# A change to a kernel

A Trainium2 kernel in raw Bass. Each change is traced through the code before it is run; then its result is given, and at the end why.

## The inputs

From the reference program:

~~~python
kernel_name = 'mk_adj_resnorm_d4_adj_r2_622e81'
~~~

The reference program's inputs, by name, type and shape:

~~~text
x: float32 [2048, 256]
adj: float32 [2048, 2048]
L0_gnn_W_stack: float32 [2, 256, 512]
L1_gnn_W: float32 [256, 256]
L2_gnn_W_neigh: float32 [256, 256]
L2_gnn_b_neigh: float32 [256]
L2_gnn_W_self: float32 [256, 256]
L2_gnn_b_self: float32 [256]
L3_gnn_W1: float32 [256, 128]
L3_gnn_b1: float32 [128]
L3_gnn_W2: float32 [128, 256]
L3_gnn_b2: float32 [256]
~~~

## The kernel

This version passes the check below. Parts that the changes do not touch are left out, as marked.

~~~python
from contextlib import ExitStack
import concourse.bass as bass
from concourse import mybir
F32 = mybir.dt.float32
F32R = mybir.dt.float32r
I32 = mybir.dt.int32
BF16 = mybir.dt.bfloat16
ALU = mybir.AluOpType
ACT = mybir.ActivationFunctionType
AX = mybir.AxisListType
P = 128
LN_EPS = 1e-5
DEG_EPS = 1e-5
SLOPE = 0.01
def before(b, u, n=1):
    for _ in range(n):
        b, u = (b, 0) if u else (b - 2, 1)
    return b, u
# ... lines 19 to 24 left out
        self.sem, self.base = sem, base
def ge(eng, signal, count):
    if isinstance(count, int) and count <= 0:
        return
    if isinstance(signal, Signal):
        eng.wait_ge(signal.sem, count + signal.base)
    else:
        eng.wait_ge(signal, count)
def alone(eng, passed):
    eng.sem_inc(passed, 1)
def adjacency_resnet(nc, x, adj, w_gat, w_gcn, w_neigh, b_neigh, w_self, b_self, w1, b1, w2, b2, out):
    N, D = x.shape
    NT = N // P
    KT = D // P
    CH = 512
    NCH = N // CH
    TPC = CH // P
# ... lines 42 to 47 stand in the diff
    x_all = x.rearrange("(t p) d -> p t d", p=P)
    adj_rows = adj.rearrange("(t p) n -> t p n", p=P)
# ... lines 50 to 57 left out
    with ctx:
        def sem(name):
            return ctx.enter_context(nc.semaphore(name))
        def sb(name, shape, dt=F32, scope=ctx):
            return scope.enter_context(nc.sbuf_tensor(name, shape, dt))
# ... lines 63 to 70 stand in the diff
        identr = sb("identr", [P, P], F32R)
        xt_h = [sb(f"xt_h{u}", [P, KT, P], F32R) for u in range(2)]
        xt_l = [sb(f"xt_l{u}", [P, KT, P], F32R) for u in range(2)]
        xs = [sb(f"xs{u}", [P, D]) for u in range(2)]
        tmp = sb("tmp", [P, D])
        zb = [sb(f"zb{u}", [P, D]) for u in range(2)]
# ... lines 77 to 79 left out
        dinv = sb("dinv", [P, NT])
        rdeg = sb("rdeg", [P, NT])
        norms = sb("norm_values", [P, 2, 8])
        stats = [norms[:, u, 0:6] for u in range(2)]
        mvt = [norms[:, u, 6:8] for u in range(2)]
        mv = sb("mv", [P, NT, 2])
# ... lines 86 to 104 left out
        weight.close()
# ... lines 106 to 112 stand in the diff
        wg_h = sb("wg_h", [P, KT, 2 * D], F32R, gat)
# ... lines 114 to 123 left out
        stat = [sb(f"stationary{u}", [P, N], F32R, gat) for u in range(2)]
# ... lines 125 to 135 left out
        pm = sb("pm", [P, NT, 2 * D], F32R)
        quick = ExitStack()
# ... lines 138 to 143 stand in the diff
        nat_all = sb("nat", [P, NCH, CH], F32, turned)
# ... lines 145 to 151 left out
        tb = [ctx.enter_context(nc.psum_tensor(f"tb{i}", [P, CH], F32)) for i in range(2)]
        ob0 = ctx.enter_context(nc.psum_tensor("ob0", [P, CH], F32))
        xb0 = ctx.enter_context(nc.psum_tensor("xb0", [P, CH], F32))
# ... lines 155 to 160 stand in the diff
        s_cst = sem("constants_ready")
# ... lines 162 to 185 left out
                def s(name, total):
                    return counter(f"gat_{name}", total)
# ... lines 188 to 224 left out
        G = [Gat(l) for l in range(LAYERS)]
        s_a16 = sem("adjacency_halves_stored")
        s_at = [sem(f"adjacency_turned_{r}") for r in range(RING)]
        s_conv = sem("adjacency_widened")
# ... lines 229 to 242 left out
        n_prj = sem("block1_projection")
        n_ph = sem("norm0_moving_hi")
        n_pl = sem("norm0_moving_lo")
        class Agg:
            def __init__(self, name, width, proj, norm, load_self, last):
                def s(what, total):
                    return counter(f"agg_{what}", total)
# ... lines 250 to 272 left out
                self.xtl = s("rows_lo", NT * bool(proj))
                self.prj = s("projection_done", NT * bool(proj))
# ... lines 275 to 288 stand in the diff
            bank = xb[t % 2] if isinstance(t, int) and t >= NT - 4 else xb0
            return bank[:, 0:D], bank[:, D:2 * D]
# ... lines 291 to 294 left out
        def unrolled(slot):
            for b in range(4, NT - 2, 2):
                slot(b, 0)
                slot(b, 1)
        block = ctx.enter_context(nc.Block())
        @block.sync
        def _(sp):
# ... lines 302 to 355 left out
            def turn_halves(t):
                sp.wait_ge(s_a16, 16 * NT)
                if t < RING - 1:
                    ge(sp, G[-1].prod, 4 * NCH + 1)
# ... lines 360 to 366 stand in the diff
                sp.dma_start(xs_rows[t], xs[u][:, :]).then_inc(n_out[u], 16)
# ... lines 368 to 371 left out
            with sp.Fori(2, NT // 2) as half:
                b = 2 * half
                for u in range(2):
# ... lines 375 to 382 stand in the diff
                ge(sp, C.tr, 4 * t + c - 3)
                sp.dma_start(nat[c], adj_rows[t][:, c * CH:(c + 1) * CH]).then_inc(C.nat[c].sem, 16)
            def stages(quick):
                for k, a in enumerate(aggs):
                    prev = aggs[k - 1] if k else None
                    if a.load_self:
                        ge(sp, prev.rout, 16 * NT)
                    if k == 0:
                        sp.wait_ge(n_prj, NT)
# ... lines 392 to 417 left out
                    def slot(b, u, fin=True):
# ... lines 419 to 422 left out
                            return
# ... lines 424 to 431 stand in the diff
                    slot(0, 1, fin=False)
# ... lines 433 to 445 left out
                    for u in range(2):
                        if a is C:
                            ge(sp, C.y, NT - 1 + u)
                            ge(sp, C.out[u], 16)
                            sp.dma_start(xres[u][:, :], xs_rows[u]).then_inc(Dg.xres[u].sem, 16)
                            ge(sp, C.rout, 16 * (u + 1))
                            sp.dma_start(rin[u][:, :], rs_rows[u]).then_inc(Dg.rin[u].sem, 16)
                        store(NT - 2, u)
                        store_self(NT - 2, u)
                for u in range(2):
                    ge(sp, F.out[u], 8 * NT)
# ... lines 457 to 464 stand in the diff
                    for c in range(NCH):
# ... lines 466 to 473 stand in the diff
            with sp.If(low > 0):
# ... lines 475 to 478 left out
        def _(pool):
# ... lines 480 to 486 left out
            nc.gpsimd.tensor_tensor(bsum[:, :], bsum[:, :], bs_raw, ALU.add).then_inc(s_bsum, 1)
            def widen(t):
                r = t % RING
# ... lines 490 to 501 stand in the diff
                    ge(pool, g.sc, 4 * t - 4)
# ... lines 503 to 518 left out
                def residual(b, u):
                    t = b + u
                    ge(pool, g.z, t + 1)
                    alone(pool, passed["gpsimd"])
                    nc.gpsimd.tensor_tensor(zb[u][:, :], zb[u][:, :], keep[:, t, :], ALU.add).then_inc(g.zx.sem, 1)
# ... lines 524 to 528 left out
                def slot(b, u, main=True, nxt=True, av=True, fin=True):
                    if fin:
                        keep_rows(*before(b, u, 2))
                    if nxt:
                        query(*after(b, u))
                    if main:
                        mask(b, u)
                    if av:
                        residual(*before(b, u))
# ... lines 538 to 545 left out
                    slot(b, 1)
# ... lines 547 to 554 stand in the diff
                t = b + u
                if a is not F:
                    ge(pool, a.r, t + 1)
                if a is Dg:
                    ge(pool, a.rin[u], 8 * b + 16)
                    nc.gpsimd.tensor_tensor(zb[u][:, :], zb[u][:, :], rin[u][:, :], ALU.add).then_inc(a.rb.sem, 1)
                elif a is E:
                    nc.gpsimd.tensor_tensor(zb[u][:, 0:HID], zb[u][:, 0:HID], bhid[:, :], ALU.add).then_inc(a.rb.sem, 1)
                else:
                    ge(pool, a.xres[u], 8 * b + 16)
                    nc.gpsimd.tensor_tensor(xres[u][:, :], xres[u][:, :], bout[:, :], ALU.add).then_inc(a.rb.sem, 1)
            def terms():
                pool.wait_ge(s_bt, 32)
                for a in (Dg, E, F):
                    with pool.Fori(0, NT // 2) as half:
# ... lines 570 to 580 stand in the diff
            with pool.If(low > 0):
# ... lines 582 to 585 left out
        def _(act):
            def copy(dst, src, **kw):
                return nc.scalar.activation(dst, src, ACT.Copy, **kw)
# ... lines 589 to 670 left out
                def lo_half(b, u):
                    t = b + u
                    ge(act, g.av, 4 * t + 4)
                    ge(act, g.rinv, t + 1)
                    ge(act, g.z, t)
                    copy(tmp[:, :], attention_bank(b, u)[:, D:2 * D], scale=rinv[u][:, :]).then_inc(g.tmp.sem, 1)
                def rows_hi(b, u):
                    if l < LAYERS - 1:
                        t = b + u
                        ge(act, g.xtr, t + 1)
                        alone(act, passed["scalar"])
                        copy(xtall_h[:, :, bass.ts(t, P)],
                             xb0[:, 0:D].rearrange("p (k i) -> p k i", k=KT)).then_inc(g.xth.sem, 1)
# ... lines 684 to 769 left out
            lo_half(NT - 2, 1)
# ... lines 771 to 783 stand in the diff
                        kt = a.proj[2]
                        ge(act, a.xtr, t + 1)
                        ge(act, a.prj, t - 1)
                        copy(xt_h[u][:, 0:kt, :], xb[u][:, 0:kt * P].rearrange("p (k i) -> p k i", k=kt))\
                            .then_inc(a.xth.sem, 1)
                def lo_half(b, u):
                    t = b + u
                    ge(act, a.mm, 4 * t + 4)
                    ge(act, a.r, t)
                    alone(act, passed["scalar"])
                    kw = {}
                    if a is C:
# ... lines 796 to 802 stand in the diff
                        ge(act, a.mv, t + 1)
                        nc.scalar.activation(sd[:, u:u + 1], mv[:, u, 1:2], ACT.Sqrt, bias=eps[:, :])\
                            .then_inc(a.sd.sem, 1)
                def keep_proj(b, u):
                    t = b + u
                    if a.proj and not a.last:
# ... lines 809 to 822 stand in the diff
                            ge(act, a.kept, n + 1)
                        ge(act, a.mm, n - 3)
                        alone(act, passed["scalar"])
                        copy(gringh[c], adjt[:, t, c * CH:(c + 1) * CH]).then_inc(a.ah.sem, 1)
                    def slot(b, u, main=True, nxt=True, ep=True, fin=True):
                        t = b + u
                        p, pp = before(b, u), before(b, u, 2)
# ... lines 830 to 860 left out
                    if a is F:
# ... lines 862 to 872 stand in the diff
                            rows_hi(*pp)
                        if a is not F and ep:
# ... lines 875 to 884 left out
                    if a.last:
                        slot(NT - 2, 1)
                        slot(NT, 0)
# ... lines 888 to 913 stand in the diff
                general()
# ... lines 915 to 917 left out
        def _(dve):
            dve.wait_ge(s_id, 2)
            nc.vector.tensor_copy(identr[:, :], ident[:, :]).then_inc(s_idr, 1)
            def rest(dst, v, h):
                return nc.vector.tensor_tensor(dst, v, h.bitcast(F32), ALU.subtract)
# ... lines 923 to 962 left out
            def layer(l, g, previous):
# ... lines 964 to 1064 left out
                def finish2(b, u):
# ... lines 1066 to 1068 left out
                    nc.vector.tensor_tensor(keep[:, t, :], keep[:, t, :], xres[u][:, :], ALU.add)\
                        .then_inc(g.rows.sem, 1)
                def finish3(b, u):
# ... lines 1072 to 1075 left out
                    nc.vector.bn_stats(stats[u][:, :], keep[:, t, :]).then_inc(g.stat.sem, 1)
                def finish4(b, u):
                    t = b + u
                    ge(dve, g.stat, t + 1)
# ... lines 1080 to 1085 stand in the diff
                    nc.vector.tensor_copy(mv[:, t, :], mvt[u][:, :]).then_inc(g.mv.sem, 1)
                def rows_lo(b, u):
                    if l < LAYERS - 1:
                        t = b + u
                        ge(dve, g.xth, t + 1)
                        cols = bass.ts(t, P)
                        rest(xtall_l[:, :, cols], xb0[:, 0:D].rearrange("p (k i) -> p k i", k=KT),
                             xtall_h[:, :, cols]).then_inc(g.xtl.sem, 1)
# ... lines 1094 to 1156 left out
                if l < LAYERS - 1:
# ... lines 1158 to 1161 left out
                    lo(NT - 2, 1, 3)
                    row_sum(NT - 2, 1)
# ... lines 1164 to 1174 stand in the diff
            lo(NT - 2, 1, 2)
            finish(NT - 2, 0)
# ... lines 1177 to 1191 left out
            scaled(NT - 2, 1)
# ... lines 1193 to 1210 stand in the diff
                        kt = a.proj[2]
                        ge(dve, a.xth, t + 1)
                        ge(dve, a.prj, t - 1)
                        rest(xt_l[u][:, 0:kt, :], xb[u][:, 0:kt * P].rearrange("p (k i) -> p k i", k=kt),
                             xt_h[u][:, 0:kt, :]).then_inc(a.xtl.sem, 1)
# ... lines 1216 to 1222 stand in the diff
                    if a in (C, Dg):
                        d = dinv if a is C else rdeg
                        nc.vector.scalar_tensor_tensor(dst, o, d[:, bass.ds(t, 1)], tmp[:, 0:w],
# ... lines 1226 to 1231 stand in the diff
                            dve.wait_ge(n_xtr, NT)
# ... lines 1233 to 1237 left out
                def residual(b, u):
                    with_residual(b, u)
                    if a.norm:
                        statistics(b, u)
# ... lines 1242 to 1248 stand in the diff
                    if not a.norm:
                        nc.vector.tensor_scalar(keep[:, t, 0:w], zb[u][:, 0:w], 0.0, None, ALU.max)\
                            .then_inc(a.new.sem, 1)
# ... lines 1252 to 1271 left out
                def norm(b, u):
                    if a.norm:
                        inverse(b, u)
                        normed(b, u)
# ... lines 1276 to 1279 left out
                def normed(b, u):
# ... lines 1281 to 1286 left out
                    nc.vector.tensor_scalar(xs[u][:, :], zb[u][:, :], mv[:, u, 0:1], rstd[:, u:u + 1],
                                            ALU.subtract, ALU.mult).then_inc(a.new.sem, 1)
                def self_term(b, u):
                    t = b + u
                    if a is C:
                        ge(dve, a.prj, t + 1)
                        ge(dve, a.pk, t + 1)
# ... lines 1294 to 1304 stand in the diff
                        ge(dve, a.mm, n - 3)
                        rest(gringl[c], adjt[:, t, c * CH:(c + 1) * CH], gringh[c]).then_inc(a.al.sem, 1)
                    def slot(b, u, main=True, nxt=True, ep=True, fin=True):
                        t = b + u
                        p, pp = before(b, u), before(b, u, 2)
# ... lines 1310 to 1342 left out
                    if a is F:
# ... lines 1344 to 1351 stand in the diff
                            total(*p)
                        if a is F:
                            y, z = before(b, u, 3), before(b, u, 4)
                            summed, ended = inside(*y, NT), inside(*z, NT)
# ... lines 1356 to 1363 left out
                            if ended:
                                normed(*z)
# ... lines 1366 to 1371 stand in the diff
                            residual(*p)
# ... lines 1373 to 1378 stand in the diff
                    unrolled(slot)
                    slot(NT - 2, 0)
                    if a.last:
                        slot(NT - 2, 1)
                        slot(NT, 0)
# ... lines 1384 to 1408 stand in the diff
                general()
# ... lines 1410 to 1412 left out
        def _(pe):
            def mm(o, l, r, start, stop):
                return nc.tensor.matmul(o, l, r, start=start, stop=stop)
# ... lines 1416 to 1537 left out
                def rows(b, u):
                    if l < LAYERS - 1:
                        t = b + u
                        ge(pe, g.new, t + 1)
                        ge(pe, g.xtl, t)
                        for k in range(KT):
                            last = nc.tensor.transpose(xb0[:, k * P:(k + 1) * P], xs[u][:, k * P:(k + 1) * P],
                                                       ident[:, :])
                        last.then_inc(g.xtr.sem, 1)
# ... lines 1547 to 1683 left out
            def general():
# ... lines 1685 to 1692 left out
                for k, a in enumerate(aggs):
# ... lines 1694 to 1708 left out
                    def slot(b, u, main=True, ep=True, fin=True):
                        for c in range(NCH):
                            if main:
                                main_sum(b, u, c)
                            if c == 1 and fin:
                                project(*before(b, u, 2))
                        if ep:
                            rows(*before(b, u))
# ... lines 1717 to 1722 left out
                    slot(NT - 2, 1)
# ... lines 1724 to 1798 stand in the diff
                exact()
# ... lines 1800 to 1819 left out
~~~

## The check

Each version is built for the chip and then run in the instruction-level simulator with its race detector on. The run must end, and the outputs must be finite and agree with the reference within bounds. A version can fail by a data race, a semaphore race, a deadlock, NaN or inf, wrong values, a read of memory that it has not written, or a refusal by the build. The simulator fills memory that was never written with NaN and refuses most reads of bytes that still belong to an earlier tile. The race detector takes semaphore waits and drains, with what follows from them, as order. Queue order serves between TensorE's matmuls and transposes, except in the row-tile case below; on another engine it does not order a compute instruction's write after an earlier compute instruction's read, whatever the distance. It also counts as data races, when nothing orders them, two engines on one PSUM bank and 32-partition quadrant, reads included; two matmuls from different row tiles of one tiling mode into one bank and quadrant; and two Pool instructions in which different Q7 cores both read or both write the same 16 partitions, the cores being counted from each operand's start partition. A wait on an engine's compute instruction covers its earlier compute instructions. Most reads of SBUF or PSUM bytes last written under another tensor's name are refused, padding included.

## Change 1, to the kernel above

~~~diff
--- before.py
+++ after.py
@@ -42,6 +42,7 @@
     LAYERS = w_gat.shape[0]
     AHEAD = NT // NCH
     RING = 4
+    QUARTERS = 4
     PIECES = [(q * TPC, (q + 1) * TPC) for q in range(NCH - 1)] + [(NT - TPC, NT - 2), (NT - 2, NT)]
     HID = w1.shape[1]
     x_rows = x.rearrange("(t p) d -> t p d", p=P)
@@ -63,8 +64,8 @@
         keep = sb("keep", [P, NT, D])
         w2h = sb("w2h", [P, KT, 2 * D], F32R)
         w2l = sb("w2l", [P, KT, 2 * D], F32R)
-        w3ah = sb("w3ah", [P, KT, HID], F32R)
-        w3al = sb("w3al", [P, KT, HID], F32R)
+        w3a = sb("w3a", [P, KT, 2 * HID], F32R)
+        w3ah, w3al = w3a[:, :, 0:HID], w3a[:, :, HID:2 * HID]
         w3bh = sb("w3bh", [P, D], F32R)
         w3bl = sb("w3bl", [P, D], F32R)
         ident = sb("ident", [P, P])
@@ -106,7 +107,7 @@
         rin = [sb(f"rin{u}", [P, D]) for u in range(2)]
         bout = sb("bout", [P, D])
         bhid = sb("bhid", [P, HID])
-        spare = sb("weight_end", [P, KT * D * 2 - 3 * D - HID])
+        part = sb("low_part", [P, KT * D * 2 - 3 * D - HID])
         gat = ExitStack()
         xtall_h = sb("xtall_h", [P, KT, N], F32R, gat)
         xtall_l = sb("xtall_l", [P, KT, N], F32R, gat)
@@ -138,6 +139,9 @@
         at16 = [sb(f"at16_{r}", [P, NT, P], BF16, quick) for r in range(RING)]
         adjr = sb("adjr", [P, NT, N], F32R, quick)
         quick.close()
+        moved = ExitStack()
+        pme = sb("pme", [P, NT, 2 * HID], F32R, moved)
+        moved.close()
         slow = ExitStack()
         adjt = sb("adjt", [P, NT, N], F32, slow)
         turned = ExitStack()
@@ -155,6 +159,8 @@
         ob = [ob0, scores[:, 0:CH]]
         xb = [xb0, scores[:, CH:2 * CH]]
         jb = [scores[:, 2 * CH:3 * CH], scores[:, 3 * CH:4 * CH]]
+        sums = [ob[0], ob[1], tb[0], tb[1]]
+        BANKS = len(sums)
         passed = {e: sem(f"waits_passed_{e}") for e in ("sync", "gpsimd", "scalar", "vector")}
         s_id = sem("identity_ready")
         s_idr = sem("identity_r_ready")
@@ -275,14 +281,18 @@
                 self.pk = s("projection_kept", NT * bool(proj))
                 self.rt = s("self_term_ready", NT * c)
                 self.rout = s("self_term_stored", 16 * NT * c)
-                self.ph = s("moving_hi", len(PIECES) * (not c))
-                self.pl = s("moving_lo", len(PIECES) * (not c))
+                self.ph = sem(f"agg_moving_hi_{name}")
+                self.pl = sem(f"agg_moving_lo_{name}")
         C = Agg("block1", D, (w2h, w2l, KT, 2 * D), True, False, False)
         Dg = Agg("block2", D, (w3ah, w3al, KT, HID), True, True, False)
         E = Agg("block3a", HID, None, False, False, False)
         F = Agg("block3b", HID, (w3bh, w3bl, 1, D), True, False, True)
         aggs = [C, Dg, E, F]
         s_bt = sem("block3_biases_loaded")
+        s_self = sem("self_loops_ready")
+        s_loop = sem("self_loops_added")
+        s_part = sem("block3_moving_low_parts")
+        s_emov = sem("block3_moving_ready")
         def attention_bank(b, u):
             return jb[1] if isinstance(b, int) and b + u == NT - 1 else ob0
         def n_banks(t):
@@ -360,7 +370,7 @@
                 elif t < RING:
                     ge(sp, G[-1].sc, 4 * NT)
                 else:
-                    sp.wait_ge(s_conv, t - RING + 1)
+                    sp.wait_ge(s_conv, QUARTERS * (t - RING + 1))
                 sp.dma_start_transpose(at16[t % RING][:, :, :], a16_rows[t]).then_inc(s_at[t % RING], 16)
             def store0(t, u):
                 sp.wait_ge(n_new, t + 1)
@@ -375,8 +385,14 @@
                     load(b, u)
                     store0(b + u - 4, u)
             turn_halves(RING - 1)
-            for t in range(NT - 4, NT):
-                store0(t, t % 2)
+            store0(NT - 4, 0)
+            store0(NT - 3, 1)
+            turn_halves(RING)
+            turn_halves(RING + 1)
+            store0(NT - 2, 0)
+            turn_halves(RING + 2)
+            turn_halves(RING + 3)
+            store0(NT - 1, 1)
             for u in range(2):
                 sp.wait_ge(n_out[u], 16 * NT // 2)
             def load_nat(t, c):
@@ -424,8 +440,8 @@
                         if fin:
                             store(*before(b, u, 2))
                         load_res(b, u)
-                        if quick and a is C and b + u + RING + 2 < NT:
-                            turn_halves(b + u + RING + 2)
+                        if quick and a is C and b + u + 2 * RING < NT:
+                            turn_halves(b + u + 2 * RING)
                         if fin:
                             store_self(*before(b, u, 2))
                     slot(0, 0, fin=False)
@@ -457,8 +473,8 @@
                 ge(sp, C.rout, 16 * NT)
             def general():
                 for r in range(RING):
-                    sp.wait_ge(s_at[r], 16)
-                sp.wait_ge(s_conv, 2)
+                    sp.wait_ge(s_at[r], 32)
+                sp.wait_ge(s_conv, QUARTERS * RING)
                 for c in range(NCH):
                     load_nat(0, c)
                 with sp.Fori(0, NT - 1) as q:
@@ -466,8 +482,6 @@
                         load_nat(q + 1, c)
                 stages(False)
             def exact():
-                for t in range(RING, RING + 2):
-                    turn_halves(t)
                 stages(True)
             sp.wait_ge(s_flag, 1)
             low = sp.value_load(anylow[0:1, 0:1])
@@ -490,12 +504,17 @@
                 pool.wait_ge(s_at[r], 16 * (t // RING + 1))
                 if t == 0:
                     ge(pool, G[-1].sc, 4 * NT)
-                if t == 2:
+                if t == 3:
+                    ge(pool, G[-1].q, NT)
+                if t == RING:
                     ge(pool, G[-1].av, 4 * NT)
                     ge(pool, G[-1].msk, 4 * NT)
                     ge(pool, G[-1].zx, NT)
-                nc.gpsimd.tensor_copy(adjr[:, t, :], at16[r][:, :, :].rearrange("p a i -> p (a i)"))\
-                    .then_inc(s_conv, 1)
+                    pool.wait_ge(n_pl, NT)
+                for q in range(QUARTERS):
+                    js = slice(q * NT // QUARTERS, (q + 1) * NT // QUARTERS)
+                    nc.gpsimd.tensor_copy(adjr[:, t, js.start * P:js.stop * P],
+                                          at16[r][:, js, :].rearrange("p a i -> p (a i)")).then_inc(s_conv, 1)
             for l, g in enumerate(G):
                 def query(b, u):
                     t = b + u
@@ -547,8 +566,8 @@
                 slot(NT - 2, 0)
                 slot(NT - 2, 1, nxt=False)
                 if l == LAYERS - 1:
-                    widen(0)
-                    widen(1)
+                    for t in range(RING):
+                        widen(t)
                 slot(NT, 0, main=False, nxt=False)
                 slot(NT, 1, main=False, nxt=False, av=False)
             def term(a, b, u):
@@ -570,11 +589,21 @@
                         b = 2 * half
                         term(a, b, 0)
                         term(a, b, 1)
+            def self_loop(t):
+                pool.wait_ge(n_pl, NT)
+                pool.wait_ge(n_prj, NT)
+                ge(pool, s_loop, t - 1)
+                nc.gpsimd.tensor_tensor(rin[t % 2][:, :], pm[:, t, 0:D].bitcast(F32), pm[:, t, D:2 * D].bitcast(F32),
+                                        ALU.add).then_inc(s_self, 1)
             def general():
                 terms()
             def exact():
-                for t in range(2, NT):
-                    widen(t)
+                for t in range(NT):
+                    self_loop(t)
+                    if t:
+                        widen_next = t + RING - 1
+                        if widen_next < NT:
+                            widen(widen_next)
                 terms()
             pool.wait_ge(s_flag, 1)
             low = pool.value_load(anylow[0:1, 0:1])
@@ -771,13 +800,18 @@
             n_deviation(NT - 1)
             n_hi(NT - 1, 1)
             n_moving(NT - 1, 1)
-            def parts(k, a):
+            def parts(k, a, quick):
                 w, prev = a.w, aggs[k - 1] if k else None
+                def bank(b, u):
+                    return sums[(b + u) % BANKS] if quick else ob[u]
                 def split(q):
                     js = slice(*PIECES[q])
-                    ge(act, prev.mm, 4 * (NT - 1) + min(q + 1, NCH))
+                    if quick and a is F:
+                        ge(act, Dg.mm, 4 * NT)
+                    else:
+                        ge(act, prev.mm, 4 * (NT - 1) + min(q + 1, NCH))
                     ge(act, prev.pk if prev.proj else prev.new, js.stop)
-                    copy(pm[:, js, 0:w], keep[:, js, 0:w]).then_inc(a.ph.sem, 1)
+                    copy(pm[:, js, 0:w], keep[:, js, 0:w]).then_inc(a.ph, 1)
                 def rows_hi(b, u):
                     t = b + u
                     if a.proj:
@@ -796,7 +830,7 @@
                         kw = {"scale": dinv[:, bass.ds(t, 1)]}
                     elif a is Dg:
                         kw = {"scale": rdeg[:, bass.ds(t, 1)]}
-                    copy(tmp[:, 0:w], ob[u][:, w:2 * w], **kw).then_inc(a.tmp.sem, 1)
+                    copy(tmp[:, 0:w], bank(b, u)[:, w:2 * w], **kw).then_inc(a.tmp.sem, 1)
                 def deviation(b, u):
                     t = b + u
                     if a.norm:
@@ -809,14 +843,18 @@
                         width = min(D, a.proj[3])
                         ge(act, a.prj, t + 1)
                         alone(act, passed["scalar"])
-                        copy(keep[:, t, 0:width], jb[u][:, 0:width]).then_inc(a.pk.sem, 1)
+                        if quick and a is Dg:
+                            act.wait_ge(s_conv, QUARTERS * NT)
+                            copy(pme[:, t, 0:HID], jb[u][:, 0:HID]).then_inc(a.pk.sem, 1)
+                        else:
+                            copy(keep[:, t, 0:width], jb[u][:, 0:width]).then_inc(a.pk.sem, 1)
                 return split, rows_hi, lo_half, deviation, keep_proj
             def general():
                 with act.Fori(0, NT) as q:
                     for c in range(NCH):
                         keep_adj(q, c)
                 for k, a in enumerate(aggs):
-                    split, rows_hi, lo_half, deviation, keep_proj = parts(k, a)
+                    split, rows_hi, lo_half, deviation, keep_proj = parts(k, a, False)
                     def hi(t, c):
                         n = 4 * t + c
                         if a is C:
@@ -862,11 +900,14 @@
                         slot(NT + 2, 0, main=False, nxt=False, ep=False, fin=False)
             def exact():
                 for k, a in enumerate(aggs):
-                    _, rows_hi, lo_half, deviation, keep_proj = parts(k, a)
+                    _, rows_hi, lo_half, deviation, keep_proj = parts(k, a, True)
+                    split = parts(k + 1, aggs[k + 1], True)[0] if not a.last else None
                     def slot(b, u, ep=True, fin=True):
                         p, pp = before(b, u), before(b, u, 2)
                         if ep:
                             lo_half(*p)
+                        if a is E and u and b % TPC == 0:
+                            split(b // TPC - 1)
                         if a is F and inside(*before(b, u, 4), NT):
                             deviation(*before(b, u, 4))
                         if fin:
@@ -888,26 +929,32 @@
                         slot(NT, 1, ep=False)
                         slot(NT + 2, 0, ep=False, fin=False)
                         slot(NT + 2, 1, ep=False, fin=False)
-                        continue
-                    lo_half(NT - 2, 0)
-                    split = parts(k + 1, aggs[k + 1])[0]
-                    split(0)
-                    rows_hi(NT - 4, 1)
-                    if a is C:
-                        split(1)
-                    deviation(NT - 2, 0)
-                    keep_proj(NT - 4, 1)
-                    if a is not C:
-                        split(1)
-                    lo_half(NT - 2, 1)
-                    rows_hi(NT - 2, 0)
-                    split(2)
-                    deviation(NT - 2, 1)
-                    keep_proj(NT - 2, 0)
-                    split(3)
-                    rows_hi(NT - 2, 1)
-                    keep_proj(NT - 2, 1)
-                    split(4)
+                    elif a is E:
+                        lo_half(NT - 2, 0)
+                        lo_half(NT - 2, 1)
+                        split(3)
+                        split(4)
+                    else:
+                        lo_half(NT - 2, 0)
+                        if a is C:
+                            split(0)
+                        rows_hi(NT - 4, 1)
+                        if a is C:
+                            split(1)
+                        deviation(NT - 2, 0)
+                        keep_proj(NT - 4, 1)
+                        lo_half(NT - 2, 1)
+                        rows_hi(NT - 2, 0)
+                        if a is C:
+                            split(2)
+                        deviation(NT - 2, 1)
+                        keep_proj(NT - 2, 0)
+                        if a is C:
+                            split(3)
+                        rows_hi(NT - 2, 1)
+                        keep_proj(NT - 2, 1)
+                        if a is C:
+                            split(4)
             act.wait_ge(s_flag, 1)
             low = act.value_load(anylow[0:1, 0:1])
             with act.If(low > 0):
@@ -1080,6 +1127,10 @@
                     ge(dve, g.mv, t - 1)
                     alone(dve, passed["vector"])
                     nc.vector.bn_aggr(mvt[u][:, :], stats[u][:, :]).then_inc(g.aggr.sem, 1)
+                def finish_last(b, u):
+                    t = b + u
+                    ge(dve, g.stat, t + 1)
+                    nc.vector.bn_aggr(mv[:, t, :], stats[u][:, :]).then_inc(g.mv.sem, 1)
                 def finish5(b, u):
                     t = b + u
                     ge(dve, g.aggr, t + 1)
@@ -1164,11 +1215,11 @@
                     scaled(NT - 2, 1)
                     degree(NT - 2, 1)
                     compare(NT - 2, 1)
-                return (finish, rows_lo), (lo, finish, finish2, finish3, finish4, finish5, row_sum, scaled)
+                return (finish, rows_lo), (lo, finish, finish2, finish3, finish4, finish5, finish_last, row_sum, scaled)
             last_layer = None
             for l, g in enumerate(G):
                 last_layer = layer(l, g, last_layer)
-            lo, finish, finish2, finish3, finish4, finish5, row_sum, scaled = last_layer[1]
+            lo, finish, finish2, finish3, finish4, finish5, finish_last, row_sum, scaled = last_layer[1]
             n_inverse(NT - 4)
             n_inverse(NT - 3)
             n_rows(NT - 4, 0)
@@ -1193,18 +1244,19 @@
             finish(NT - 2, 1)
             finish2(NT - 2, 1)
             finish3(NT - 2, 1)
-            finish4(NT - 2, 1)
-            finish5(NT - 2, 1)
+            finish_last(NT - 2, 1)
             n_inverse(NT - 1)
             n_rows(NT - 1, 1)
             n_lo(NT - 1, 1)
             n_moving(NT - 1, 1)
-            def parts(k, a):
+            def parts(k, a, quick):
                 w, prev = a.w, aggs[k - 1] if k else None
+                def bank(b, u):
+                    return sums[(b + u) % BANKS] if quick else ob[u]
                 def split(q):
                     js = slice(*PIECES[q])
                     ge(dve, a.ph, q + 1)
-                    rest(pm[:, js, w:2 * w], keep[:, js, 0:w], pm[:, js, 0:w]).then_inc(a.pl.sem, 1)
+                    rest(pm[:, js, w:2 * w], keep[:, js, 0:w], pm[:, js, 0:w]).then_inc(a.pl, 1)
                 def rows_lo(b, u):
                     t = b + u
                     if a.proj:
@@ -1216,7 +1268,7 @@
                 def total(b, u):
                     t = b + u
                     ge(dve, a.tmp, t + 1)
-                    dst, o = zb[u][:, 0:w], ob[u][:, 0:w]
+                    dst, o = zb[u][:, 0:w], bank(b, u)[:, 0:w]
                     if a is F:
                         ge(dve, a.xtr, t - 1)
                         dst = rin[u][:, 0:w]
@@ -1226,6 +1278,11 @@
                                                        ALU.mult, ALU.add).then_inc(a.r.sem, 1)
                     else:
                         nc.vector.tensor_tensor(dst, o, tmp[:, 0:w], ALU.add).then_inc(a.r.sem, 1)
+                    if quick and a is C:
+                        dve.wait_ge(s_self, t + 1)
+                        ge(dve, a.r, t + 1)
+                        nc.vector.scalar_tensor_tensor(zb[u][:, :], rin[u][:, :], dinv[:, bass.ds(t, 1)], zb[u][:, :],
+                                                       ALU.mult, ALU.add).then_inc(s_loop, 1)
                 def rows_free(b, u):
                     if isinstance(b, int) and b == 0:
                         if not k:
@@ -1242,7 +1299,9 @@
                         mean_variance(b, u)
                 def with_residual(b, u):
                     t = b + u
-                    if a is C:
+                    if a is C and quick:
+                        dve.wait_ge(s_loop, t + 1)
+                    elif a is C:
                         ge(dve, a.r, t + 1)
                     else:
                         ge(dve, a.rb, t + 1)
@@ -1294,11 +1353,20 @@
                         ge(dve, a.rout, 16 * t)
                         nc.vector.tensor_tensor(rst[:, :], jb[u][:, D:2 * D], bsum[:, :], ALU.add)\
                             .then_inc(a.rt.sem, 1)
-                steps = (with_residual, statistics, mean_variance, inverse, normed)
+                def moving_lo(b, u):
+                    t = b + u
+                    if quick and a is Dg:
+                        ge(dve, a.pk, t + 1)
+                        dve.wait_ge(s_emov, t)
+                        rest(part[:, :], jb[u][:, 0:HID], pme[:, t, 0:HID]).then_inc(s_part, 1)
+                        dve.wait_ge(s_part, t + 1)
+                        nc.vector.tensor_tensor(pme[:, t, HID:2 * HID], jb[u][:, HID:2 * HID], part[:, :], ALU.add)\
+                            .then_inc(s_emov, 1)
+                steps = (with_residual, statistics, mean_variance, inverse, normed, moving_lo)
                 return split, rows_lo, total, residual, norm, self_term, steps
             def general():
                 for k, a in enumerate(aggs):
-                    split, rows_lo, total, residual, norm, self_term, _ = parts(k, a)
+                    split, rows_lo, total, residual, norm, self_term, _ = parts(k, a, False)
                     def lo(t, c):
                         n = 4 * t + c
                         ge(dve, a.ah, n + 1)
@@ -1344,8 +1412,9 @@
                         slot(NT + 2, 0, main=False, nxt=False, ep=False, fin=False)
             def exact():
                 for k, a in enumerate(aggs):
-                    _, rows_lo, total, residual, norm, self_term, steps = parts(k, a)
-                    with_residual, statistics, mean_variance, inverse, normed = steps
+                    _, rows_lo, total, residual, norm, self_term, steps = parts(k, a, True)
+                    with_residual, statistics, mean_variance, inverse, normed, moving_lo = steps
+                    split = parts(k + 1, aggs[k + 1], True)[0] if not a.last else None
                     def slot(b, u, ep=True, fin=True):
                         p, pp = before(b, u), before(b, u, 2)
                         if ep:
@@ -1366,6 +1435,12 @@
                             if summed:
                                 mean_variance(*y)
                             return
+                        if a is E:
+                            if not u and b % TPC == 2 and b > 2:
+                                split(b // TPC - 1)
+                            if fin:
+                                residual(*pp)
+                            return
                         if fin:
                             rows_lo(*pp)
                         if ep:
@@ -1373,6 +1448,7 @@
                             norm(*p)
                         if fin:
                             self_term(*pp)
+                            moving_lo(*pp)
                     slot(0, 1, fin=False)
                     slot(2, 0)
                     slot(2, 1)
@@ -1384,25 +1460,40 @@
                         slot(NT, 1, ep=False)
                         slot(NT + 2, 0, ep=False, fin=False)
                         slot(NT + 2, 1, ep=False, fin=False)
-                        continue
-                    total(NT - 2, 0)
-                    split = parts(k + 1, aggs[k + 1])[0]
-                    rows_lo(NT - 4, 1)
-                    residual(NT - 2, 0)
-                    split(0)
-                    norm(NT - 2, 0)
-                    self_term(NT - 4, 1)
-                    split(1)
-                    total(NT - 2, 1)
-                    rows_lo(NT - 2, 0)
-                    residual(NT - 2, 1)
-                    norm(NT - 2, 1)
-                    split(2)
-                    self_term(NT - 2, 0)
-                    rows_lo(NT - 2, 1)
-                    split(3)
-                    self_term(NT - 2, 1)
-                    split(4)
+                    elif a is E:
+                        total(NT - 2, 0)
+                        residual(NT - 4, 1)
+                        total(NT - 2, 1)
+                        residual(NT - 2, 0)
+                        split(3)
+                        residual(NT - 2, 1)
+                        split(4)
+                    else:
+                        total(NT - 2, 0)
+                        rows_lo(NT - 4, 1)
+                        residual(NT - 2, 0)
+                        if a is C:
+                            split(0)
+                        norm(NT - 2, 0)
+                        self_term(NT - 4, 1)
+                        moving_lo(NT - 4, 1)
+                        if a is C:
+                            split(1)
+                        total(NT - 2, 1)
+                        rows_lo(NT - 2, 0)
+                        residual(NT - 2, 1)
+                        norm(NT - 2, 1)
+                        if a is C:
+                            split(2)
+                        self_term(NT - 2, 0)
+                        moving_lo(NT - 2, 0)
+                        if a is C:
+                            split(3)
+                        rows_lo(NT - 2, 1)
+                        self_term(NT - 2, 1)
+                        moving_lo(NT - 2, 1)
+                        if a is C:
+                            split(4)
             dve.wait_ge(s_flag, 1)
             low = dve.value_load(anylow[0:1, 0:1])
             with dve.If(low > 0):
@@ -1724,75 +1815,129 @@
                     slot(NT, 0, main=False)
                     slot(NT, 1, main=False, ep=False)
             def exact():
-                def main_sum(k, b, u, c, signals=1):
-                    a, t = aggs[k], b + u
+                def moving_ready(k, j):
+                    a = aggs[k]
+                    if a is C:
+                        pe.wait_ge(n_pl, j + 1)
+                    elif a is E:
+                        pe.wait_ge(s_emov, j + 1)
+                    elif j in [p[0] for p in PIECES]:
+                        pe.wait_ge(a.pl, [p[0] for p in PIECES].index(j) + 1)
+                def bank_free(k, t):
+                    if t >= BANKS:
+                        ge(pe, aggs[k].r, t - BANKS + 1)
+                    elif k:
+                        ge(pe, aggs[k - 1].r, NT - BANKS + 1 + t)
+                    elif t == 0:
+                        ge(pe, G[-1].z, NT - 1)
+                    elif t == 1:
+                        ge(pe, G[-1].ex, 4 * NT)
+                    else:
+                        ge(pe, G[-1].al, 4 * NT)
+                def sum_over(k, t, first, stop):
+                    a = aggs[k]
                     w = a.w
-                    parts(k, a)[0](b, u, c)
-                    if a is C and c == 0:
-                        pe.wait_ge(s_conv, t + 1)
-                    for q in range(TPC):
-                        j = c * TPC + q
-                        if a is C and t < 2 and j == NT - 1:
-                            pe.wait_ge(n_pl, NT)
-                        last = mm(ob[u][:, 0:2 * w], adjr[:, t, j * P:(j + 1) * P], pm[:, j, 0:2 * w], j == 0,
-                                  j == NT - 1 and a is not C)
-                        if TPC - signals <= q < TPC - 1:
-                            last.then_inc(a.mm.sem, 1)
-                    if c == NCH - 1 and a is C:
-                        last = mm(ob[u][:, 0:2 * w], identr[:, :], pm[:, t, :], False, True)
-                    if signals:
-                        last.then_inc(a.mm.sem, 1)
-                main_sum(0, 0, 0, 0)
-                main_sum(0, 0, 1, 0, signals=0)
-                main_sum(0, 0, 0, 1)
-                main_sum(0, 0, 1, 1, signals=0)
+                    moving = pme if a is E else pm
+                    for j in range(first, stop):
+                        if j == 0:
+                            bank_free(k, t)
+                            if a is C:
+                                pe.wait_ge(s_conv, QUARTERS * (t + 1))
+                        if t < BANKS:
+                            moving_ready(k, j)
+                        done = mm(sums[t % BANKS][:, 0:2 * w], adjr[:, t, j * P:(j + 1) * P], moving[:, j, 0:2 * w],
+                                  j == 0, j == NT - 1)
+                        if j >= NT - NCH:
+                            done.then_inc(a.mm.sem, 1)
+                def chunk(k, c, *tiles):
+                    for t in tiles:
+                        sum_over(k, t, c * TPC, (c + 1) * TPC)
+                def end_sums(k, first):
+                    for t in range(BANKS):
+                        sum_over(k, t, first, NT)
+                C_rows, C_project = parts(0, C)[1:]
+                D_rows, _ = parts(1, Dg)[1:]
+                F_rows, F_project = parts(3, F)[1:]
+                def D_project(b, u):
+                    t = b + u
+                    ge(pe, Dg.xtl, t + 1)
+                    if t < 2:
+                        ge(pe, C.pk, NT)
+                        ge(pe, C.rt, NT)
+                    pe.wait_ge(s_emov, t - 1) if t > 1 else None
+                    for h in range(KT):
+                        mm(jb[u][:, 0:2 * HID], xt_h[u][:, h, :], w3a[:, h, :], h == 0, False)
+                        last = mm(jb[u][:, 0:HID], xt_l[u][:, h, :], w3a[:, h, 0:HID], False, h == KT - 1)
+                    last.then_inc(Dg.prj.sem, 1)
+                def tile(t):
+                    return t // 2 * 2, t % 2
+                def body(k, rows, project):
+                    ended = iter([(step, i) for i in range(NT) for step in (rows, project)])
+                    def steps(n):
+                        for _ in range(n):
+                            step, i = next(ended)
+                            step(*tile(i))
+                    for t in range(BANKS, NT):
+                        for c in range(NCH):
+                            chunk(k, c, t)
+                            if project and (c % 2 == 0 or t in (BANKS + 4, BANKS + 6)):
+                                steps(1)
+                chunk(0, 0, 0, 1, 2, 3)
+                chunk(0, 1, 0, 1)
                 n_rows(NT - 1, 1)
-                main_sum(0, 0, 0, 2)
-                main_sum(0, 0, 1, 2, signals=0)
+                chunk(0, 1, 2, 3)
                 n_proj(NT - 1, 1)
-                main_sum(0, 0, 0, NCH - 1)
-                main_sum(0, 0, 1, NCH - 1, signals=NCH)
-                for k, a in enumerate(aggs):
-                    _, rows, project = parts(k, a)
-                    def slot(b, u, fin=True, late=False):
-                        if a is F and fin:
-                            rows(*before(b, u, 2))
-                        for c in range(NCH):
-                            main_sum(k, b, u, c)
-                            if late and u and c == 0:
-                                project(0, 0)
-                            if late and not u and c == NCH - 1:
-                                rows(0, 0)
-                            if late and u and c == 1:
-                                rows(0, 1)
-                            if late and u and c == NCH - 1:
-                                project(0, 1)
-                            if a is not F and c == 0 and fin:
-                                rows(*before(b, u, 2))
-                            if c == NCH - 2 and fin:
-                                project(*before(b, u, 2))
-                    slot(2, 0, fin=False, late=True)
-                    slot(2, 1, fin=False, late=True)
-                    unrolled(slot)
-                    slot(NT - 2, 0)
-                    slot(NT - 2, 1)
-                    if a.last:
-                        for u in range(2):
-                            rows(NT - 2, u)
-                            project(NT - 2, u)
-                        continue
-                    main_sum(k + 1, 0, 0, 0)
-                    rows(NT - 2, 0)
-                    main_sum(k + 1, 0, 0, 1)
-                    main_sum(k + 1, 0, 1, 0, signals=0)
-                    project(NT - 2, 0)
-                    main_sum(k + 1, 0, 1, 1, signals=0)
-                    rows(NT - 2, 1)
-                    main_sum(k + 1, 0, 0, 2)
-                    project(NT - 2, 1)
-                    main_sum(k + 1, 0, 1, 2, signals=0)
-                    main_sum(k + 1, 0, 0, NCH - 1)
-                    main_sum(k + 1, 0, 1, NCH - 1, signals=NCH)
+                chunk(0, 2, 0, 1, 2, 3)
+                end_sums(0, NT - NCH)
+                body(0, C_rows, C_project)
+                C_rows(NT - 2, 0)
+                chunk(1, 0, 0, 1)
+                C_project(NT - 2, 0)
+                chunk(1, 0, 2, 3)
+                chunk(1, 1, 0, 1)
+                C_rows(NT - 2, 1)
+                chunk(1, 1, 2, 3)
+                C_project(NT - 2, 1)
+                chunk(1, 2, 0, 1, 2, 3)
+                end_sums(1, NT - NCH)
+                body(1, D_rows, D_project)
+                D_rows(NT - 2, 0)
+                chunk(2, 0, 0, 1)
+                D_project(NT - 2, 0)
+                chunk(2, 0, 2, 3)
+                chunk(2, 1, 0, 1, 2, 3)
+                chunk(2, 2, 0, 1)
+                D_rows(NT - 2, 1)
+                chunk(2, 2, 2, 3)
+                for t in range(BANKS):
+                    sum_over(2, t, NT - 4, NT - 2)
+                D_project(NT - 2, 1)
+                for t in range(BANKS):
+                    sum_over(2, t, NT - 2, NT - 1)
+                end_sums(2, NT - 1)
+                body(2, None, None)
+                for c in range(NCH - 1):
+                    chunk(3, c, 0, 1, 2, 3)
+                for t in range(BANKS):
+                    sum_over(3, t, NT - 4, NT - 2)
+                end_sums(3, NT - 2)
+                for t in range(BANKS, NT):
+                    first = t - BANKS if t < BANKS + 2 else t - 2
+                    if t == BANKS + 1:
+                        first = 2
+                    for c in range(NCH):
+                        if c == 0:
+                            F_rows(*tile(first))
+                        chunk(3, c, t)
+                        if c == 1:
+                            F_project(*tile(first))
+                        if t < BANKS + 2 and c == 2:
+                            F_rows(*tile(first + 1))
+                        if t < BANKS + 2 and c == 3:
+                            F_project(*tile(first + 1))
+                for u in range(2):
+                    F_rows(NT - 2, u)
+                    F_project(NT - 2, u)
             pe.wait_ge(s_flag, 1)
             low = pe.value_load(anylow[0:1, 0:1])
             with pe.If(low < 1):
~~~

### Trace

1. Hunks in order.
- Constants: `QUARTERS = 4`.
- SBUF: `w3ah`/`w3al` become views of `w3a`; `spare` becomes `part`; `pme` is new, in a scope opened after `quick.close()`.
- PSUM: `sums = [ob[0], ob[1], tb[0], tb[1]]`, four rotating banks.
- Semaphores: plain `ph`/`pl`, plus `s_self`, `s_loop`, `s_part`, `s_emov`.
- Sync: `s_conv` is counted in quarters and the half turns come earlier.
- Pool: `widen` in quarters with new waits; `self_loop` writes `rin`.
- ACT: `parts(k, a, quick)`, `bank`, `keep_proj` into `pme` for `Dg`, and F's `split` moved into E's slots.
- DVE: `finish_last`, the self-loop addition, `moving_lo`, and the same moves of `split`.
- PE: `exact` is rewritten around `sum_over`, which sets the order of the `a.mm` increments.

2. Sizes. `PIECES` has `NCH - 1` plus 2 entries and `split(0)` to `split(4)` are called, so NCH = 4. CH = 512 gives N = 2048, NT = 16, TPC = 4. `w3bh` is `[P, D]` for an input of width HID with one k-tile, so HID = 128. `sums[...][:, 0:2 * w]` with D = 256 fills one bank of 512 fp32. KT = 2.
`part` has 2*256*2 - 768 - 128 = 128 columns, which is HID. `rest(part[:, :], jb[u][:, 0:HID], ...)` therefore has matching shapes.
`pme` is 16*256*4 = 16 KiB, and the four `at16` tiles are 4*16*128*2 = 16 KiB. `pme` lies where the `at16` tiles were and adds no peak.

3. Is `pme` written while `at16` is still read? ACT does `act.wait_ge(s_conv, QUARTERS * NT)` = 64 before the first copy, so every `widen` has finished. DVE writes the low half after `ge(dve, a.pk, t + 1)`. PE reads tile j after `s_emov >= j + 1`, which follows both halves. This closes.

4. Do ACT and DVE meet in `jb[u]`? `moving_lo` waits for `a.pk >= t + 1`, so the ACT read is done. `D_project(t)` waits for `s_emov >= t - 1`, so tile t-2 has been read by both before it is overwritten. `part` is reused only after `s_emov >= t`. This closes.

5. `self_loop`. Tile 0 writes `rin[0]`, tile 1 writes `rin[1]`, and tile 2 waits for `s_loop >= 1`, by which time tile 0 has been consumed. DVE waits for `s_self >= t + 1` and for its own `a.r >= t + 1` before the in-place update of `zb`. Pool reads `pm`, which is SBUF, and the operands are fp32 views, so no PSUM is touched.
Can Dg's `split` overwrite `pm` under Pool? `split(0)` waits for `C.pk >= 4`. Those rows were projected after `with_residual`, which waits for `s_loop`, so Pool's reads of tiles 0 to 3 are over. The later load of `rin[u]` waits for `C.y` at 15 + u; if `y` marks the residual of a tile, the buffer is free. The line incrementing it is left out.

6. Sync and Pool progress. `turn_halves(8)` waits for `s_conv >= 20`, that is `widen(4)`, which Pool issues after `self_loop(1)`, whose `s_loop` wait is 0. A middle trip: `widen(11)` follows `self_loop(8)`, which waits for `s_loop >= 7`, while PE needs it only for C tile 11. There is no cycle in the printed lines.

7. Increments of `a.mm`. The line is `if j >= NT - NCH: done.then_inc(a.mm.sem, 1)`, so j = 12, 13, 14 and 15 each add one. For C and Dg, `end_sums(k, 12)` finishes tile 0 (count 4), then tile 1 (8), tile 2 (12) and tile 3 (16). The consumer waits `ge(act, a.mm, 4 * t + 4)`: 4, 8, 12, 16. This agrees.

8. E is ordered differently: `for t in range(BANKS): sum_over(2, t, NT - 4, NT - 2)`, then `D_project(NT - 2, 1)`, then `sum_over(2, t, NT - 2, NT - 1)` for each tile, then `end_sums(2, NT - 1)`.
By hand:
- First loop, j = 12 and 13: tile 0 brings the count to 2, tile 1 to 4, tile 2 to 6, tile 3 to 8.
- Second loop, j = 14: tiles 0 to 3 bring it to 9, 10, 11, 12.
- Third loop, j = 15: 13, 14, 15, 16.

Tile 0 is complete only at 13, but `lo_half` for tile 0 waits for 4. Four is reached by tile 1's j = 13, with two matmuls into `sums[0]` still to come.

9. Does another wait hold ACT back? The printed `lo_half` has `ge(act, a.mm, 4 * t + 4)`, `ge(act, a.r, t)` with t = 0, and `alone`. E adds no wait before `copy(tmp[:, 0:w], bank(b, u)[:, w:2 * w])`.
Program order places it after Dg's `keep_proj(NT - 2, 1)`, which needs `D_project(14, 1)` and hence a count of at least 8; the wait for 4 is already met. Afterwards PE's j = 15 needs `s_emov >= 16`, which DVE supplies only after that same `keep_proj`. PE's remaining writes are thus due while ACT is free to read. Nothing orders PE's j = 15 write to `sums[0]` before ACT's read.

10. The bank is `ob0`, on all four quadrants. The Trainium skill's PSUM page says two engines on one bank and quadrant at once raise a collision that the hardware does not arbitrate, so synchronisation must be by bank. Here ACT reads a bank that PE still writes, and it would also read an incomplete sum. Tile 1 waits for 8, also met before its end at 14. DVE's `total` relies on `a.tmp`, so it is exposed too.

11. F repeats it: `sum_over(3, t, NT - 4, NT - 2)` over four tiles gives 8, then `end_sums(3, NT - 2)` finishes tile 0 at 10, while its reader waits for 4. PE's j = 14 waits for `F.pl >= 5`, after ACT's `split(4)`; ACT may then read early again.

12. One more place: ACT's E slot has `if a is E and u and b % TPC == 0: split(b // TPC - 1)`. If the left-out calls include `slot(0, 1)`, this is `split(-1)`, waiting for `E.new >= 16` too early, which would hang. DVE guards its form with `b > 2`. The ACT calls are left out, so this stays open. In that slot `lo_half(0)` comes before the `split`, so the unordered read is met first either way.

13. `finish_last` writes `mv[:, t, :]` and increments `g.mv` directly after `g.stat`; the dropped `aggr` increment had its reader in `finish5`, which is dropped with it. This closes.

14. Weighing: the early read of `sums[0]` in E follows from printed counts (4 awaited, 13 needed) on any schedule, and F repeats it. The possible `split(-1)` hang ranks second, resting on unseen calls. The forecast is a data race between ACT and PE in a PSUM bank.

Verdict before the run: it fails with a data race (chance of passing: 6 in 100).

### Result

The version deadlocked.

~~~text
DeadlockException: Deadlock detected!
simulate(): machine quiescent with 5 timeline(s) still parked — deadlock:
  Core 0: PE waits for DVE, DVE waits for ACT, ACT waits for PE.
  The program has branches, so an instruction said to be still to come may never run.
  Core 0: PE is stuck at I-10880 (EventSemaphore, just before kernel.py:1506): agg_rows_lo (Sem217) is 13 and must be >= 14. DVE I-7411 (TensorTensor, kernel.py:969) would add 1, but comes 1 instruction after I-7410, where DVE is stuck; 34 more instructions would add to it.
  Core 0: DVE is stuck at I-7410 (EventSemaphore, just before kernel.py:969): agg_rows_hi (Sem216) is 13 and must be >= 14. ACT I-3764 (Activation, kernel.py:617) would add 1, but comes 3 instructions after I-3760, where ACT is stuck; 34 more instructions would add to it.
  Core 0: ACT is stuck at I-3760 (EventSemaphore, just before kernel.py:617): agg_sums_done (Sem203) is 60 and must be >= 61. PE I-10887 (Matmult, kernel.py:1506) would add 1, but comes 7 instructions after I-10880, where PE is stuck; 323 more instructions would add to it.
  Core 0: SP is stuck at I-630 (DMACopy, kernel.py:429): agg_self_term_ready (Sem220) is 13 and must be >= 14. DVE I-7432 (TensorTensor, kernel.py:1354) would add 1, but comes 12 instructions after I-7410, where DVE is stuck; 2 more instructions would add to it.
  ... the rest is left out
~~~

## Trying a fix

PE, at 13 of 14 on `agg_rows_lo`, is in `C_project` of tile 13. DVE's `rows_lo(NT - 4, 1)` needs `agg_rows_hi` 14. ACT issues that only after Dg's `split(0)`, which waits for 4 * 15 + 1 = 61 on `agg_sums_done`; it is 60. `body` projects tile 13 after chunk 2 of tile 15, but `if j >= NT - NCH:` gives tile 15's first increment at j = 12. `split(q)` needs one increment per finished chunk. From tile `BANKS` on, chunks run in order, so that rule can return there; delaying `split` would only move the wait. The first four tiles need their last four matmuls together, which E and F break (steps 8 and 11). ACT's E slot likely also runs at b = 0, calling `split(-1)` (step 12). The message's end is cut.

~~~diff
--- before.py
+++ after.py
@@ -907,5 +907,5 @@
                         if ep:
                             lo_half(*p)
-                        if a is E and u and b % TPC == 0:
+                        if a is E and u and b % TPC == 0 and b > 0:
                             split(b // TPC - 1)
                         if a is F and inside(*before(b, u, 4), NT):
@@ -1848,5 +1848,5 @@
                         done = mm(sums[t % BANKS][:, 0:2 * w], adjr[:, t, j * P:(j + 1) * P], moving[:, j, 0:2 * w],
                                   j == 0, j == NT - 1)
-                        if j >= NT - NCH:
+                        if j >= NT - NCH if t < BANKS else j % TPC == TPC - 1:
                             done.then_inc(a.mm.sem, 1)
                 def chunk(k, c, *tiles):
@@ -1910,16 +1910,10 @@
                 D_rows(NT - 2, 1)
                 chunk(2, 2, 2, 3)
-                for t in range(BANKS):
-                    sum_over(2, t, NT - 4, NT - 2)
                 D_project(NT - 2, 1)
-                for t in range(BANKS):
-                    sum_over(2, t, NT - 2, NT - 1)
-                end_sums(2, NT - 1)
+                end_sums(2, NT - NCH)
                 body(2, None, None)
                 for c in range(NCH - 1):
                     chunk(3, c, 0, 1, 2, 3)
-                for t in range(BANKS):
-                    sum_over(3, t, NT - 4, NT - 2)
-                end_sums(3, NT - 2)
+                end_sums(3, NT - NCH)
                 for t in range(BANKS, NT):
                     first = t - BANKS if t < BANKS + 2 else t - 2
~~~

Chunk 0 of tile 15 now brings the count to 61, so `split(0)` and `rows_hi` of tile 13 run before PE needs them. Every tile still adds four. In E and F tiles 0 to 3 end at 4, 8, 12 and 16, as their readers wait. `D_project` of tile 15 now precedes E's last chunk and does not depend on it. The guard leaves splits 0 to 4 once each. The main risk is a second fault in bank reuse or in left-out waits that the deadlock hid. Chance of passing: 70 in 100.

The patched version failed with a data race.

~~~text
RaceCondition: Single-core race (core 0)
WRITE(zb0) without proper synchronization with prior op READ(zb0) which is DVE instruction #948, but this WRITE is only synchronized with DVE instructions through #947.
Prior Instruction I-7876 : DVE TensorScalarPtr wait:S[agg_term_added]>=17 out=[dt.float32@keep_set:[[4096, 128], [1, 128]]] in=[dt.float32@zb0_set:[[256, 128], [1, 128]], 0] op0=AluOpType.max reverse0=False op1=AluOpType.bypass reverse1=False apply_transpose=False is_tensor_scalar_addr=False is_scalar_tensor_tensor=False is_tensor_tensor_scan=False negate_second_output=False  update:S[agg_rows_ready]++1
Current Instruction I-7878 : DVE TensorTensor wait:S[agg_lo_half_ready]>=35 out=[dt.float32@zb0_set:[[256, 128], [1, 128]]] in=[dt.float32@tb0_set:[[512, 128], [1, 128]], dt.float32@tmp_set:[[256, 128], [1, 128]]] op=AluOpType.add  update:S[agg_sum_ready]++1
~~~

### A second try, on top of the first

The deadlock is gone; a fault it hid now shows. Both instructions are DVE's. The prior one, #948, is E's clamp in `residual`: it reads `zb[0]` and adds to `agg_rows_ready`. The current one is E's `total` of a later tile, writing `zb[0]` from `tb0`; with `sums[t % BANKS]` that is likely tile 2, after the clamp of tile 0. The change made E's slot run `total(*p)` and then `residual(*pp)`. Of DVE's signals, ACT's `lo_half` of tile t waits only for `a.r` at t, which covers `total` of tile t - 1 and what precedes it. `residual` of tile t - 2 now comes after that and is uncovered; DVE's queue does not order the write. The tail has the same order. A wait in `total` for `a.new` at t - 1 covers every tile and keeps the delay.

~~~diff
--- before.py
+++ after.py
@@ -1269,4 +1269,6 @@
                     t = b + u
                     ge(dve, a.tmp, t + 1)
+                    if quick and a is E:
+                        ge(dve, a.new, t - 1)
                     dst, o = zb[u][:, 0:w], bank(b, u)[:, 0:w]
                     if a is F:
~~~

Each E `total` from tile 2 on now waits for the clamp of the tile that last used its `zb` buffer. In the slots and the tail that clamp stands earlier in DVE's queue, so the wait cannot block for good; tiles 0 and 1 ask for counts of at most 0, which `ge` skips. C and Dg keep clamp or norm before the next `total`. The remaining risk is F, which the run may not have reached and whose waits are partly left out. Chance of passing: 80 in 100.

The patched version passed the check.

The pass confirms the four edits and the wait on `a.new` together. The reordered ends of E and F and the guard `b > 0` had no run alone, and nothing ran on a chip. The last patch cures the race by ordering each write after the read it endangers. The first patch puts tile 15's projection before the last four matmuls of E's tiles 0 to 3, where the change had placed it among them. "delaying `split` would only move the wait" is false: `split(0)` behind `rows_hi(NT - 4, 1)` also breaks that cycle.

## Why change 1 failed

A wait that counts parts of a tile may be met late, but the increment that meets it must not lie behind work that needs the waiter. Before the change, PE signalled once per chunk in every tile but tile 1, so chunk 0 of tile 15 released ACT's early `split(0)`. The new line moved that increment behind the projection of tile 13, which needs ACT's `rows_hi` after that `split(0)`. A chip would hang too: the Trainium skill's page on debugging hangs names unsatisfiable semaphore waits as a cause.

The second rule is the check's: on DVE, queue order does not place a write after an earlier read. Whether a chip would go wrong there was not tried. E's `residual` formerly stood before the next tile's `total`, so a wait reached through ACT covered it.

The trace in hindsight. Step 7 quoted the new increment line, checked it only against `4 * t + 4`, and wrote "This agrees". The other printed reader, which counts chunks, was never tested. Step 6 looked for cycles only along Sync and Pool, so its "There is no cycle in the printed lines" had not been tested along PE, DVE and ACT. No step unrolled `body` at t = 15 beside ACT's tail, and none compared E's new `total` and `residual` order with the reuse of `zb`.

Step 14's ranking was wrong, because the hang comes in C, before E. The early reads of steps 8 to 11 do follow from the printed counts, but no run reported them. The patched version removes them by finishing the first four tiles of E and F one after another over their last four matmuls. It also guards step 12's call, but whether `slot(0, 1)` exists on ACT rests on left-out lines and stays open.

To carry over. When a change moves the increments of a counter, recount every wait on it, including those that count parts of a tile, and trace whether the last part's increment lies behind work that needs the waiter. When it moves a read later on its engine, check again what orders the next write of that buffer.
